# A change to a kernel

A Trainium2 kernel in raw Bass. Each change is traced through the code before it is run; then its result is given, and at the end why.

## The inputs

From the reference program:

~~~python
kernel_name = 'mk_perceiver_d1_seqx_r4_9ce5fa'
~~~

The reference program's inputs, by name, type and shape:

~~~text
x: float32 [2, 256, 256]
ctx_1024: float32 [2, 4096, 256]
L0_xattn_Wq: float32 [256, 1024]
L0_xattn_bq: float32 [1024]
L0_xattn_Wk: float32 [256, 1024]
L0_xattn_bk: float32 [1024]
L0_xattn_Wv: float32 [256, 1024]
L0_xattn_bv: float32 [1024]
L0_xattn_Wo: float32 [1024, 256]
L0_xattn_bo: float32 [256]
L0_attn_W_q: float32 [256, 256]
L0_attn_W_k: float32 [256, 256]
L0_attn_W_v: float32 [256, 256]
L0_attn_W_o: float32 [256, 256]
L0_attn_W_down_kv: float32 [256, 64]
L0_attn_W_up_k: float32 [64, 256]
L0_attn_W_up_v: float32 [64, 256]
L0_ffn_w_gate: float32 [704, 256]
L0_ffn_w_up: float32 [704, 256]
L0_ffn_w_down: float32 [256, 704]
~~~

## The kernel

This version passes the check below. Parts that the changes do not touch are left out, as marked.

~~~python
from contextlib import ExitStack
import concourse.bass as bass
from concourse import mybir
ALU = mybir.AluOpType
ACT = mybir.ActivationFunctionType
AX = mybir.AxisListType
F32 = mybir.dt.float32
F32R = mybir.dt.float32r
P = 128
def cross_attention(nc, x, ctx, Wq, bq, Wk, bk, Wv, bv, Wo, ident, y):
    B, S, D = x.shape
    CTX = ctx.shape[1]
    KT = D // P
    HD = 64
    H = Wq.shape[1] // HD
    QT = S // P
    CH = 1024
    NCH = CTX // CH
    PIECE = 512
    NP = CTX // PIECE
    PAIRS = H // 2
    STEPS = 2 * NCH
    GP = B * PAIRS
    N = GP * STEPS
    LEAD = 4
    KPP = PIECE // P
    TB = CH // (2 * P)
    SCALE = float(HD) ** -0.5
    EPS = 1e-5
    assert STEPS == NP and TB * QT == 8
    with ExitStack() as st:
        def ps(name, shape):
            return st.enter_context(nc.psum_tensor(name, shape, F32))
        def tile(name, shape, dt=F32):
            return st.enter_context(nc.sbuf_tensor(name, shape, dt))
        def sem(name):
            return st.enter_context(nc.semaphore(name))
# ... lines 38 to 40 left out
        psW = ps("psW", [P, 512])
# ... lines 42 to 51 left out
        oT = tile("oT", [P, 2, NCH, S])
# ... lines 53 to 64 left out
        prep_banks = [psT[:, 0, :], psT[:, 1, :]] + [psS[:, a, b:b + 512] for a in range(QT) for b in (0, 512)]
        negm = tile("negm", [P, 2, QT, NCH])
        lsum = tile("lsum", [P, 2, QT, NCH])
        negM = tile("negM", [P, 2 * QT])
        dif = tile("dif", [P, 2, QT, NCH])
        edif = tile("edif", [P, 2, QT, NCH])
        le = tile("le", [P, 2, QT, NCH])
        L = tile("L", [P, 2 * QT])
        rL = tile("rL", [P, 2 * QT])
        wts = tile("wts", [P, 2, QT, NCH])
        oweighed = tile("oweighed", [P, NCH, 2 * HD])
        on = tile("on", [P, QT, 2 * HD])
        o2T = tile("o2T", [P, S])
        biases = tile("biases", [P, PAIRS, 4])
        bias = tile("bias", [P, 4])
        bqT = tile("bqT", [P, H])
        bnst = tile("bnst", [P, 6])
        mv = tile("mv", [P, B * QT, 2])
        sd = tile("sd", [P, B * QT])
        epst = tile("epst", [P, 1])
        xn = prob[:, :, :].rearrange("p a (b d) -> p (a b) d", d=D)[:, 0:B * QT, :]
        s_x, s_bias, s_bo = sem("s_x"), sem("s_bias"), sem("s_bo")
        ctx_in = [sem(f"ctx_in{i}") for i in range(3)]
        khi_ok = sem("khi_ok")
        raw_k, raw_v, raw_q, wo_in = sem("raw_k"), sem("raw_v"), sem("raw_q"), sem("wo_in")
        ident_ok, const_ok = sem("ident_ok"), sem("const_ok")
        ln_step, sd_ok, xn_ok, xnT_ps, xnT_h, xnT_l = (sem(f"ln{i}") for i in range(6))
        bq8_ok, bias_ok = sem("bq8_ok"), sem("bias_ok")
        prep_ps, prep_h, prep_l = sem("prep_ps"), sem("prep_h"), sem("prep_l")
        k_ps, v_ps, kraw_ok, k_split = sem("k_ps"), sem("v_ps"), sem("kraw_ok"), sem("k_split")
        vt_ps, vraw_ok = sem("vt_ps"), sem("vraw_ok")
        v_hi, v_lo = sem("v_hi"), sem("v_lo")
        wk_ok, wv_ok, wq_ok = sem("wk_ok"), sem("wv_ok"), sem("wq_ok")
        q_ps, qraw_ok, q_ok = sem("q_ps"), sem("qraw_ok"), sem("q_ok")
# ... lines 99 to 102 left out
        post_ps, comb = sem("post_ps"), sem("comb")
        o2_ps, o2_ok, y_ps, y_ok = sem("o2_ps"), sem("o2_ok"), sem("y_ps"), sem("y_ok")
        def wait(eng, s, val):
            if isinstance(val, int) and val <= 0:
                return
            eng.wait_ge(s, val)
        def column(g):
            return g % PAIRS if isinstance(g, int) else g
        def pairs(eng, body):
            for b in range(B):
                lo = b * PAIRS
                body(lo, 0, b)
                for g in range(lo + 1, lo + PAIRS - 1):
                    body(g, g - lo, b)
                body(lo + PAIRS - 1, PAIRS - 1, b)
        def piece_of(g, c, b, s):
            if s < NP - LEAD:
                return g, c, b, s + LEAD, True
            if isinstance(g, int) and c == PAIRS - 1:
                return g + 1, 0, b + 1, s + LEAD - NP, b + 1 < B
            return g + 1, c + 1, b, s + LEAD - NP, True
        def is_first(g):
            return isinstance(g, int) and g == 0
        def is_last(g):
            return isinstance(g, int) and g == GP - 1
        def preps(g, b):
            return isinstance(g, int) and g % PAIRS == PAIRS - 1 and b + 1 < B
        def prep_at_x1(g, b, s):
            return preps(g, b) and s not in (0, 1, STEPS - 2)
# ... lines 132 to 134 left out
        def _(sp):
# ... lines 136 to 138 left out
            def load_w(g, c):
                for k, (w, s, used) in enumerate(((Wk, raw_k, wk_ok), (Wv, raw_v, wv_ok), (Wq, raw_q, wq_ok))):
                    wait(sp, used, g * (4 if w is Wq else 2))
                    sp.dma_start(wraw[:, k, :, :], w.rearrange("(t p) n -> p t n", p=P)[:, :, bass.ds(c * P, P)])\
                        .then_inc(s, 16)
# ... lines 144 to 155 left out
            def body(g, c, b):
                if not is_last(g):
                    ng, nc_, _, _, _ = piece_of(g, c, b, NP - 1)
                    load_w(ng, nc_)
                if preps(g, b):
                    for n in range(NP):
                        sp.wait_ge(prep_ps, 2 * ((b + 1) * NP + n))
                        sp.dma_start(cst[:, :, :], ctx_t[b + 1, n]).then_inc(ctx_in[0], 16)
                wait(sp, y_ps, g)
                sp.dma_start(wo[:, :], Wo[bass.ds(c * P, P), :]).then_inc(wo_in, 16)
            pairs(sp, body)
        @block.gpsimd
        def _(pool):
            pool.memset(ident[:, :], 0.0).then_inc(const_ok, 1)
            pool.memset(epst[:, :], EPS).then_inc(const_ok, 1)
            pool.wait_ge(const_ok, 2)
            pool.affine_select(out=ident[:, :], in_=ident[:, :], compare_op=ALU.not_equal, fill=1.0, base=0,
                               pattern=[[-1, P]], channel_multiplier=1).then_inc(ident_ok, 1)
            def split_w(g, k, w_s, raw, done):
                wait(pool, raw, 16 * (g + 1))
                src = wraw[:, k, :, :]
                pool.tensor_copy(w_s[:, 0, :, :], src).then_inc(done, 1)
                wait(pool, done, 2 * g + 1)
                pool.tensor_tensor(w_s[:, 1, :, :], src, w_s[:, 0, :, :].bitcast(F32), ALU.subtract)\
                    .then_inc(done, 1)
                wait(pool, done, 2 * g + 2)
            def split_wq(g):
                wait(pool, raw_q, 16 * (g + 1))
                src = wraw[:, 2, :, :].rearrange("p t (h d) -> p t h d", h=2)
                for twin in range(2):
                    pool.tensor_copy(wq_s[:, 0, :, :, twin, :], src).then_inc(wq_ok, 1)
                wait(pool, wq_ok, 4 * g + 2)
                for twin in range(2):
                    pool.tensor_tensor(wq_s[:, 1, :, :, twin, :], src, wq_s[:, 0, :, :, 0, :].bitcast(F32),
                                       ALU.subtract).then_inc(wq_ok, 1)
                wait(pool, wq_ok, 4 * g + 4)
# ... lines 192 to 209 left out
            def body(g, c, b):
                for s in range(STEPS):
                    n = g * STEPS + s
                    pg, _, _, slot, some = piece_of(g, c, b, s)
                    if s == NP - LEAD - 1 and not is_last(g):
                        wait(pool, vt_ps, n + LEAD + 1)
                        split_w(g + 1, 1, wv_s, raw_v, wv_ok)
                        wait(pool, k_ps, n + LEAD + 1)
                        split_w(g + 1, 0, wk_s, raw_k, wk_ok)
                    if s == NP - LEAD + 1 and not is_last(g):
# ... lines 220 to 225 left out
        def _(pe):
# ... lines 227 to 241 left out
            def turn(n, t):
                if t == 0:
                    wait(pe, exp_ok, 2 * n + 2)
                wait(pe, pl_ok, 4 * n + t - 1)
                for k in range(2):
                    for qt in range(QT):
                        last = pe.transpose(psT[:, t % 2, k * S + qt * P:k * S + qt * P + P],
                                            prob[:, qt, (2 * t + k) * P:(2 * t + k + 1) * P], ident[:, :])
                last.then_inc(t_ok, 1)
            def values(n, s, t):
                c, h = s // 2, s % 2
                wait(pe, pl_ok, 4 * n + t + 1)
                if t == 0:
                    wait(pe, oc_ok, n)
                if h == 0:
                    wait(pe, v_lo, n + t // 2 + 1)
                for k in range(2):
                    kt = 2 * t + k
                    w = v[:, 2 * c + kt // KPP, kt % KPP, h, :, :].rearrange("p a d -> p (a d)")
                    mm(psO[:, 0:S], w, pT_hi[:, t, k * S:(k + 1) * S], start=(kt == 0), stop=False)
                    last = mm(psO[:, 0:S], w, pT_lo[:, t, k * S:(k + 1) * S], start=False,
                              stop=(kt == 2 * TB - 1))
                last.then_inc(av_ok, 1)
            def project(w_s, w_ok, pg, slot, done):
                if slot == 0:
                    wait(pe, w_ok, 2 * pg + 2)
                for i, (a, x_) in enumerate(((0, ctxT_hi), (1, ctxT_hi), (0, ctxT_lo))):
                    for kt in range(KT):
                        last = mm(psW[:, :], w_s[:, a, kt, :], x_[:, kt, slot * PIECE:(slot + 1) * PIECE],
                                  start=(i == 0 and kt == 0), stop=(i == 2 and kt == KT - 1))
                last.then_inc(done, 1)
            def turn_v():
                for k in range(KPP):
                    last = pe.transpose(psW[:, k * P:(k + 1) * P], vraw[:, k * P:(k + 1) * P], ident[:, :])
                last.then_inc(v_ps, 1)
            def project_q(g, b):
                wait(pe, wq_ok, 4 * g + 4)
                for h in range(2):
                    for i, (a, x_) in enumerate(((0, xnT_hi), (1, xnT_hi), (0, xnT_lo))):
                        for kt in range(KT):
                            last = mm(psW[:, h * S:(h + 1) * S],
                                      wq_s[:, a, kt, h, :, :].rearrange("p a d -> p (a d)"),
                                      x_[:, kt, b * S:(b + 1) * S],
                                      start=(i == 0 and kt == 0), stop=(i == 2 and kt == KT - 1))
                last.then_inc(q_ps, 1)
            def turn_ctx(arrived, count, src, kt, dst):
                wait(pe, arrived, count)
                for k in range(KPP):
                    last = pe.transpose(dst[:, k * P:(k + 1) * P], src[:, k, kt * P:(kt + 1) * P], ident[:, :])
                last.then_inc(prep_ps, 1)
            def post(g, h, qt):
                for c in range(NCH):
                    last = pe.transpose(psW[:, c * P:(c + 1) * P], oT[:, h, c, qt * P:(qt + 1) * P], ident[:, :])
                last.then_inc(post_ps, 1)
            def turn_o(g):
                for qt in range(QT):
                    last = pe.transpose(psW[:, qt * P:(qt + 1) * P], on[:, qt, :], ident[:, :])
                last.then_inc(o2_ps, 1)
            def project_o(g):
                wait(pe, wo_in, 16 * (g + 1))
                for qt in range(QT):
                    last = mm(psW[:, qt * D:(qt + 1) * D], o2T[:, qt * P:(qt + 1) * P], wo[:, :],
                              start=True, stop=True)
                last.then_inc(y_ps, 1)
            pe.wait_ge(ident_ok, 1)
            for kt in range(KT):
                pe.wait_ge(xn_ok, B * QT)
# ... lines 309 to 320 left out
            for m in range(LEAD):
                wait(pe, prep_l, 2 * m + 2)
                wait(pe, qraw_ok, 2)
                wait(pe, v_lo, m)
                project(wv_s, wv_ok, 0, m, vt_ps)
                pe.wait_ge(vraw_ok, m + 1)
# ... lines 327 to 332 left out
            def body(g, c, b):
                for s in range(STEPS):
# ... lines 335 to 337 left out
                    if not last_step:
                        for qt in range(QT):
                            scores(n + 1, (s + 1) % STEPS, qt, g + 1 if s == STEPS - 1 else g)
                    turn(n, 0)
                    turn(n, 1)
                    if preps(g, b) and s > 0:
                        wait(pe, prep_l, 2 * ((b + 1) * NP + s))
                    elif b > 0 and isinstance(g, int) and c == 0 and s == 0:
                        wait(pe, prep_l, 2 * (b + 1) * NP)
                    elif s == 1 and not is_first(g):
                        wait(pe, comb, 8 * (g - 1) + 3)
                    elif s == 2 and not is_first(g):
                        wait(pe, comb, 8 * (g - 1) + 7)
                    elif s == 3 and not is_first(g):
                        wait(pe, o2_ok, g)
                    elif s == 4 and not is_first(g):
                        wait(pe, y_ok, g)
                    if some:
                        wait(pe, v_lo, n + LEAD)
                        project(wv_s, wv_ok, pg, slot, vt_ps)
                    turn(n, 2)
                    values(n, s, 0)
                    if some:
                        wait(pe, vraw_ok, n + LEAD + 1)
                        project(wk_s, wk_ok, pg, slot, k_ps)
                    if s in (0, 1) and not is_first(g):
                        wait(pe, oc_ok, (g - 1) * STEPS + 7 + s)
                        wait(pe, kraw_ok, n + LEAD + 1)
                        post(g - 1, s, 0)
                    if s == STEPS - 2 and not is_last(g):
                        wait(pe, kraw_ok, n + LEAD + 1)
                        project_q(g + 1, b + 1 if preps(g, b) else b)
                    if prep_at_x1(g, b, s):
                        wait(pe, kraw_ok, n + LEAD + 1)
                        turn_ctx(ctx_in[0], 16 * (3 + s + 1), cst, 0, psW)
                    turn(n, 3)
                    values(n, s, 1)
                    if some:
                        if s in (0, 1) and not is_first(g):
                            wait(pe, comb, 8 * (g - 1) + 4 * s + 1)
                        elif s == STEPS - 2:
                            wait(pe, qraw_ok, 2 * (g + 2))
                        elif prep_at_x1(g, b, s):
                            wait(pe, prep_l, 2 * ((b + 1) * NP + s) + 1)
                        else:
                            wait(pe, kraw_ok, n + LEAD + 1)
                        turn_v()
                    values(n, s, 2)
                    values(n, s, 3)
                    if s < 4 and not is_first(g):
                        wait(pe, v_lo, n + LEAD + 1)
                    if s in (0, 1) and not is_first(g):
                        post(g - 1, s, 1)
                    elif s == 2 and not is_first(g):
                        wait(pe, comb, 8 * g)
                        turn_o(g - 1)
                    elif s == 3 and not is_first(g):
                        wait(pe, o2_ok, g)
                        project_o(g - 1)
                    if preps(g, b):
                        for kt in range(1 if prep_at_x1(g, b, s) else 0, KT):
                            if kt and not prep_at_x1(g, b, s):
                                wait(pe, prep_l, 2 * ((b + 1) * NP + s) + 1)
                            elif s in (0, 1):
                                wait(pe, comb, 8 * (g - 1) + 4 * s + 3)
                            elif s == 2:
                                wait(pe, o2_ok, g)
                            elif s == 3:
                                wait(pe, y_ok, g)
                            else:
                                wait(pe, v_lo, n + LEAD + 1)
                            turn_ctx(ctx_in[0], 16 * (3 + s + 1), cst, kt, psW)
            pairs(pe, body)
            wait(pe, oc_ok, N)
            wait(pe, y_ok, GP - 1)
            wait(pe, v_lo, N)
            for k, (h, qt) in enumerate(((0, 0), (0, 1), (1, 0), (1, 1))):
                wait(pe, comb, 8 * (GP - 1) + 2 * k - 1 if k else 0)
                post(GP - 1, h, qt)
            pe.wait_ge(comb, 8 * GP)
            turn_o(GP - 1)
            pe.wait_ge(o2_ok, GP)
            project_o(GP - 1)
        @block.scalar
        def _(act):
            def split_hi(dst, src, done):
                act.activation(dst, src, ACT.Copy).then_inc(done, 1)
            def exp(n, s, qt, g):
                c, h = s // 2, s % 2
                wait(act, max_ok, 2 * n + qt + 1)
                if qt == 0:
                    wait(act, t_ok, 4 * n)
                if s == 0 and qt == 0:
                    wait(act, le_ok, g)
                act.activation(prob[:, qt, :], psS[:, qt, :], ACT.Exp, bias=negm[:, h, qt, c:c + 1],
                               accum_out=lsum[:, h, qt, c:c + 1]).then_inc(exp_ok, 1)
            def raw_k_(m, pg, slot):
                if slot == 0:
                    wait(act, bias_ok, pg + 1)
                wait(act, k_ps, m + 1)
                wait(act, k_split, 4 * (m - 1))
                act.activation(kraw[:, slot % 2, :], psW[:, :], ACT.Identity, bias=bias[:, 0:1])\
                   .then_inc(kraw_ok, 1)
            def v_raw(m):
                wait(act, vt_ps, m + 1)
                act.activation(vraw[:, :], psW[:, :], ACT.Copy).then_inc(vraw_ok, 1)
            def v_hi_(m, slot):
                wait(act, v_ps, m + 1)
                split_hi(v[:, slot, :, :, 0, :], psW[:, :].rearrange("p (k h d) -> p k h d", k=KPP, h=2), v_hi)
            def q_raw(g):
                wait(act, bias_ok, g + 1)
                wait(act, q_ps, g + 1)
                for h in range(2):
                    act.activation(qraw[:, h, :], psW[:, h * S:(h + 1) * S], ACT.Identity, scale=SCALE,
                                   bias=bias[:, 2 + h:3 + h]).then_inc(qraw_ok, 1)
            def prep_hi(count, kt, piece, src):
                wait(act, prep_ps, 2 * count + kt + 1)
                split_hi(ctxT_hi[:, kt, piece * PIECE:(piece + 1) * PIECE], src, prep_h)
            def p_hi(n, t):
                wait(act, t_ok, 4 * n + t + 1)
                wait(act, av_ok, 4 * n + t - TB + 1)
                split_hi(pT_hi[:, t, :], psT[:, t % 2, :], ph_ok)
            def o2(g):
                wait(act, o2_ps, g + 1)
                act.activation(o2T[:, :], psW[:, 0:S], ACT.Identity, bias=bias[:, 1:2])\
                   .then_inc(o2_ok, 1)
            act.wait_ge(ln_step, 2 * B * QT)
            act.wait_ge(const_ok, 2)
            act.activation(sd[:, :], mv[:, :, 1], ACT.Sqrt, bias=epst[:, 0:1]).then_inc(sd_ok, 1)
            for kt in range(KT):
# ... lines 468 to 479 left out
            def body(g, c, b):
                for s in range(STEPS):
# ... lines 482 to 495 left out
                    if prep_at_x1(g, b, s):
                        prep_hi((b + 1) * NP + s, 0, s, psW[:, :])
                    p_hi(n, 3)
                    if some:
                        v_hi_(n + LEAD, slot)
                    if not (is_last(g) and s == STEPS - 1):
                        for qt in range(QT):
                            exp(n + 1, (s + 1) % STEPS, qt, g + 1 if s == STEPS - 1 else g)
                    wait(act, av_ok, 4 * n + 4)
                    if s == 0:
                        wait(act, post_ps, 4 * g - 2)
                    if s == 1:
                        wait(act, post_ps, 4 * g)
                    act.activation(oT[:, s % 2, s // 2, :], psO[:, 0:S], ACT.Copy).then_inc(oc_ok, 1)
                    if s == 2 and not is_first(g):
                        o2(g - 1)
                    if preps(g, b):
                        for kt in range(1 if prep_at_x1(g, b, s) else 0, KT):
                            prep_hi((b + 1) * NP + s, kt, s, psW[:, :])
            pairs(act, body)
            o2(GP - 1)
        @block.vector
        def _(dve):
            def maximum(n, s, qt, g):
                c, h = s // 2, s % 2
                wait(dve, s_ok, 2 * n + qt + 1)
                dve.tensor_reduce(negm[:, h, qt, c:c + 1], psS[:, qt, :], AX.X, ALU.max, negate=True)\
                   .then_inc(max_ok, 1)
            def p_lo(n, t):
                wait(dve, ph_ok, 4 * n + t + 1)
                dve.tensor_tensor(pT_lo[:, t, :], psT[:, t % 2, :], pT_hi[:, t, :].bitcast(F32), ALU.subtract)\
                   .then_inc(pl_ok, 1)
            def v_lo_(m, slot):
                wait(dve, v_hi, m + 1)
                dve.tensor_tensor(v[:, slot, :, :, 1, :], psW[:, :].rearrange("p (k h d) -> p k h d", k=KPP, h=2),
                                  v[:, slot, :, :, 0, :].bitcast(F32), ALU.subtract).then_inc(v_lo, 1)
            def split_q(g):
                wait(dve, qraw_ok, 2 * g + 2)
                wait(dve, s_ok, 2 * STEPS * g)
                dve.tensor_copy(q_hi[:, :, :], qraw[:, :, :]).then_inc(q_ok, 1)
                wait(dve, q_ok, 2 * g + 1)
                dve.tensor_tensor(q_lo[:, :, :], qraw[:, :, :], q_hi[:, :, :].bitcast(F32), ALU.subtract)\
                   .then_inc(q_ok, 1)
            def prep_lo(count, kt, piece, src):
                wait(dve, prep_h, 2 * count + kt + 1)
                keys = slice(piece * PIECE, (piece + 1) * PIECE)
                dve.tensor_tensor(ctxT_lo[:, kt, keys], src, ctxT_hi[:, kt, keys].bitcast(F32), ALU.subtract)\
                   .then_inc(prep_l, 1)
            def weigh(g):
                v4 = lambda a: a[:, :, :, :].rearrange("p h q c -> p (h q) c")
                wide = lambda a: a[:, :].unsqueeze(2).to_broadcast([P, 2 * QT, NCH])
                wait(dve, max_ok, 2 * STEPS * (g + 1))
                dve.tensor_reduce(negM[:, :], v4(negm), AX.X, ALU.min).then_inc(negM_ok, 1)
                wait(dve, negM_ok, g + 1)
                dve.tensor_tensor(v4(dif), wide(negM), v4(negm), ALU.subtract).then_inc(dif_ok, 1)
            def weigh_end(g):
                v4 = lambda a: a[:, :, :, :].rearrange("p h q c -> p (h q) c")
                wide = lambda a: a[:, :].unsqueeze(2).to_broadcast([P, 2 * QT, NCH])
                wait(dve, edif_ok, g + 1)
                wait(dve, exp_ok, 2 * STEPS * (g + 1))
                dve.tensor_tensor(v4(le), v4(edif), v4(lsum), ALU.mult).then_inc(le_ok, 1)
                wait(dve, le_ok, g + 1)
                dve.tensor_reduce(L[:, :], v4(le), AX.X, ALU.add).then_inc(L_ok, 1)
                wait(dve, L_ok, g + 1)
                dve.reciprocal(rL[:, :], L[:, :]).then_inc(rL_ok, 1)
                wait(dve, rL_ok, g + 1)
                dve.tensor_tensor(v4(wts), v4(edif), wide(rL), ALU.mult).then_inc(wts_ok, 1)
            def combine(g, k):
                h, qt = k // QT, k % QT
                base = 8 * g + 2 * k
                wait(dve, post_ps, 4 * g + k + 1)
                if k == 0:
                    wait(dve, wts_ok, g + 1)
                    wait(dve, o2_ps, g)
                wait(dve, comb, base)
                dve.tensor_tensor(oweighed[:, :, :], psW[:, :].rearrange("p (c d) -> p c d", c=NCH),
                                  wts[:, h, qt, :].unsqueeze(2).to_broadcast([P, NCH, 2 * HD]), ALU.mult)\
                   .then_inc(comb, 1)
                wait(dve, comb, base + 1)
                dve.tensor_reduce(on[:, qt, h * HD:(h + 1) * HD],
                                  oweighed[:, :, :].rearrange("p c (a d) -> p d (c a)", a=2), AX.X, ALU.add)\
                   .then_inc(comb, 1)
            def add_y(g, b):
                wait(dve, y_ps, g + 1)
                wait(dve, y_ok, g)
                rows = y[:, b * QT:(b + 1) * QT, :].rearrange("p q d -> p (q d)")
                dve.tensor_tensor(rows, psW[:, :], rows, ALU.add).then_inc(y_ok, 1)
            def take_bias(g, c):
                wait(dve, kraw_ok, STEPS * g)
                wait(dve, o2_ok, g - 1)
                dve.tensor_scalar(bias[:, :].unsqueeze(1), biases[:, bass.ds(c, 1), :], 1.0, None, ALU.mult)\
                   .then_inc(bias_ok, 1)
            dve.wait_ge(s_x, 16)
# ... lines 589 to 604 left out
            dve.tensor_scalar(biases[:, :, 2:4], bqT[:, :].rearrange("p (a h) -> p a h", h=2), SCALE, None,
                              ALU.mult).then_inc(bq8_ok, 1)
            dve.wait_ge(bq8_ok, 1)
            take_bias(0, 0)
# ... lines 609 to 616 left out
            def body(g, c, b):
                for s in range(STEPS):
# ... lines 619 to 629 left out
                    p_lo(n, 0)
                    p_lo(n, 1)
                    if more:
                        maximum(n + 1, (s + 1) % STEPS, 1, g)
                    p_lo(n, 2)
                    if s in (0, 1) and not is_first(g):
                        combine(g - 1, 2 * s)
                    if s == STEPS - 2 and not is_last(g):
                        split_q(g + 1)
                    if prep_at_x1(g, b, s):
                        prep_lo((b + 1) * NP + s, 0, s, psW[:, :])
                    p_lo(n, 3)
                    if some:
                        v_lo_(n + LEAD, slot)
                    if s in (0, 1) and not is_first(g):
                        combine(g - 1, 2 * s + 1)
                    if s == 3 and not is_first(g):
                        add_y(g - 1, b - 1 if isinstance(g, int) and c == 0 else b)
                    if s == NP - LEAD - 1:
                        take_bias(g + 1, piece_of(g, c, b, NP - 1)[1])
                    if preps(g, b):
                        for kt in range(1 if prep_at_x1(g, b, s) else 0, KT):
                            prep_lo((b + 1) * NP + s, kt, s, psW[:, :])
            pairs(dve, body)
            for k in range(2 * QT):
                combine(GP - 1, k)
            add_y(GP - 1, B - 1)
def self_attention_and_ffn(nc, W_q, W_k, W_v, W_o, W_down_kv, W_up_k, W_up_v, bo, w_gate, w_up, w_down, ident, y,
                           out):
    D = W_q.shape[0]
    KT = D // P
    R = y.shape[1]
    QT = 2
    B = R // QT
    S = QT * P
    H = 16
    HD = D // H
    HPT = P // HD
    DL = W_down_kv.shape[1]
    DECAY = 0.01
    EPS = 1e-5
    U = B * H
    F = w_gate.shape[0]
    BLOCK = 16
    FT = (F + P - 1) // P
    FH = FT // 2
    LASTF = F - (FT - 1) * P
    WCH = FH * D
    DCH = F
    CHUNKS = 6
    OPS = 10
    NG = 12
    WPU = 2
    rows_of = lambda j: min(P, F - j * P)
    with ExitStack() as st:
        def ps(name, shape):
            return st.enter_context(nc.psum_tensor(name, shape, F32))
        def tile(name, shape, dt=F32):
            return st.enter_context(nc.sbuf_tensor(name, shape, dt))
        def sem(name):
            return st.enter_context(nc.semaphore(name))
# ... lines 691 to 717 left out
        oT = tile("sa_oT", [P, KT, R * P])
# ... lines 719 to 764 left out
        at = {key: n for n, key in enumerate(plan)}
        def weight_rows(c):
            if c < 4:
                return win[:, c // 2, FH * (c % 2):FH * (c % 2) + FH, :].rearrange("p j d -> p (j d)")
            return wdn[:, c - 4, :]
        def quantized_at(c):
            return OPS * (c + 1)
        def turns_at(i):
            for c in range(CHUNKS):
                if i in (5 * c + 7, 5 * c + 8):
                    return 2 * c + i - (5 * c + 7)
            return None
        block = st.enter_context(nc.Block())
        @block.sync
        def _(sp):
            sp.dma_start(bot[:, :], bo.rearrange("(o n) -> o n", o=1).to_broadcast([P, D])).then_inc(bo_in, 16)
            for i, a in enumerate((W_k, W_v, W_q)):
                sp.dma_start(w[:, i, :, :], a.rearrange("(t p) n -> p t n", p=P)).then_inc(w_in[i], 16)
# ... lines 783 to 800 left out
        def _(pool):
            pool.memset(win[:, :, FT - 1, :], 0.0).then_inc(zero_ok, 1)
            pool.memset(epst[:, :], EPS).then_inc(const, 1)
            pool.memset(hm[:, :], 1.0).then_inc(const, 1)
            pool.iota(rel[:, :, :], [[P, QT], [-1, S]], base=0, channel_multiplier=1,
                      allow_small_or_imprecise_dtypes=True).then_inc(const, 1)
            pool.wait_ge(const, 3)
            pool.affine_select(out=hm[:, :], in_=hm[:, :], compare_op=ALU.is_ge, fill=0.0, base=0,
                               pattern=[[-HD, HPT]], channel_multiplier=1).then_inc(masks, 1)
            pool.wait_ge(masks, 1)
            pool.affine_select(out=hm[:, :], in_=hm[:, :], compare_op=ALU.is_ge, fill=0.0, base=HD - 1,
                               pattern=[[HD, HPT]], channel_multiplier=-1).then_inc(masks, 1)
        @block.tensor
        def _(pe):
            mm = pe.matmul
            def step(key, emit):
                n = at[key]
                if n >= 2:
                    pe.wait_ge(proj_ok, n - 1)
                emit(psP[:, n % 2, :]).then_inc(proj_ps, 1)
            def turn_x(kt):
                def emit(dst):
                    for r in range(R):
                        last = pe.transpose(dst[:, r * P:(r + 1) * P], xn[:, r, kt * P:(kt + 1) * P], ident[:, :])
                    return last
                return emit
            def product(pairs):
                def emit(dst):
                    for i, (a, b) in enumerate(pairs):
                        last = mm(dst[0:a.shape[1], 0:b.shape[1]], a, b, start=(i == 0),
                                  stop=(i == len(pairs) - 1))
                    return last
                return emit
            def rows_of_v(half):
                def emit(dst):
                    for j in range(2):
                        r = 2 * half + j
                        last = mm(dst[:, j * D:(j + 1) * D], latT[:, r * P:(r + 1) * P], wu[:, 1, :],
                                  start=True, stop=True)
                    return last
                return emit
            cols = lambda d: slice(d * P, (d + 1) * P)
            pe.wait_ge(xn_ok, R)
            for kt in range(KT):
                step(("x", kt), turn_x(kt))
            pe.wait_ge(proj_ok, at[("x", 1)] + 1)
            pe.wait_ge(w_in[0], 16)
            pe.wait_ge(w_in[1], 16)
# ... lines 849 to 853 left out
            pe.wait_ge(w_in[4], 16)
            pe.wait_ge(proj_ok, at[("kv", 1)] + 1)
            step(("lat", 0), product([(wd[:, kt, :], kvT[:, kt, :]) for kt in range(KT)]))
            pe.wait_ge(w_in[5], 16)
            pe.wait_ge(w_in[6], 16)
            pe.wait_ge(proj_ok, at[("lat", 0)] + 1)
            for d in range(KT):
                step(("k", d), product([(wu[:, 0, cols(d)], latT[:, :])]))
            for half in range(2):
                step(("v", half), rows_of_v(half))
            def scores(u):
                b, h = u // H, u % H
                if u == 0:
                    pe.wait_ge(proj_ok, at[("k", 1)] + 1)
                if b == 0:
                    pe.wait_ge(qm_ok, h + 1)
# ... lines 870 to 876 left out
            def turn(u):
                pe.wait_ge(exp_ok, 2 * (u + 1))
                if u >= 2:
                    pe.wait_ge(pT_ok, u - 1)
                for kt in range(KT):
                    for qt in range(QT):
                        last = pe.transpose(psT[:, u % 2, kt, qt * P:(qt + 1) * P],
                                            pr[:, u % 2, qt, kt * P:(kt + 1) * P], ident[:, :])
                last.then_inc(t_ok, 1)
            def values(u):
                b, h = u // H, u % H
                if u == 0:
                    pe.wait_ge(proj_ok, len(plan))
                pe.wait_ge(pT_ok, u + 1)
                for qt in range(QT):
                    for kt in range(KT):
                        last = mm(psO[:, b, qt, h * HD:(h + 1) * HD], pT[:, u % 2, kt, qt * P:(qt + 1) * P],
                                  vr[:, b * KT + kt, h * HD:(h + 1) * HD], start=(kt == 0), stop=(kt == KT - 1))
                last.then_inc(av_ok, 1)
# ... lines 896 to 940 left out
            def turn_xq(half):
                pe.wait_ge(xq_ok, half + 1)
                for kt in range(KT):
                    for j in range(2):
                        r = 2 * half + j
                        last = pe.transpose(psX[:, half, (KT * kt + j) * P:(KT * kt + j + 1) * P],
                                            xnf[:, r, kt * P:(kt + 1) * P], ident[:, :])
                last.then_inc(xt_ps, 1)
            def gate_up(r):
                pe.wait_ge(xt_ok, r // 2 + 1)
                if r == 0:
                    pe.wait_ge(x1_ok, R + 2)
                else:
                    pe.wait_ge(gu_free, r)
                for m, dst in enumerate((psG, psU)):
                    for c0, c1 in ((0, 512), (512, F)):
                        for kt in range(KT):
                            last = mm(dst[:, c0:c1], xqT[:, kt, r * P:(r + 1) * P], wgT[:, m, kt, c0:c1],
                                      start=(kt == 0), stop=(kt == KT - 1))
                last.then_inc(gu_ps, 1)
# ... lines 961 to 986 left out
        def _(act):
# ... lines 988 to 993 left out
            act.activation(rel[:, :, :], relf[:, :, :], ACT.Exp, scale=-DECAY).then_inc(decay_a, 1)
            def copy_out(key, dst, width=512, rows=P):
                n = at[key]
                act.wait_ge(proj_ps, n + 1)
                act.activation(dst, psP[0:rows, n % 2, 0:width], ACT.Copy).then_inc(proj_ok, 1)
            for kt in range(KT):
                copy_out(("x", kt), xnT[:, kt, :])
# ... lines 1001 to 1044 left out
            for kt in range(KT):
                act.wait_ge(out_ps, kt + 1)
                act.activation(oT[:, kt, :], psP[:, kt, :], ACT.Copy).then_inc(out_ok, 1)
            for half in range(2):
                act.wait_ge(fstat_ok, 4 * half + 4)
# ... lines 1050 to 1078 left out
        def _(dve):
            dve.wait_ge(bo_in, 16)
            for r in range(R):
                dve.tensor_tensor(y[:, r, :], y[:, r, :], bot[:, :], ALU.add).then_inc(x1_ok, 1)
            for r in range(R):
                dve.wait_ge(x1_ok, r + 1)
# ... lines 1085 to 1095 left out
            dve.wait_ge(decay_a, 2)
            dve.tensor_scalar(decay[:, :, :], rel[:, :, :], float(D) ** -0.5, None, ALU.mult).then_inc(decay_ok, 1)
            dve.wait_ge(masks, 2)
            for h in range(H):
                dve.wait_ge(proj_ok, at[("q", h // HPT)] + 1)
                dve.tensor_scalar(qm[:, h, :], qT[:, h // HPT, :], hm[:, h % HPT:h % HPT + 1], None, ALU.mult)\
                   .then_inc(qm_ok, 1)
            dve.wait_ge(decay_ok, 1)
            I32 = mybir.dt.int32
            def quantize(op, src, a, m, amax, rs, done):
# ... lines 1106 to 1110 left out
                if op == 0:
                    dve.tensor_reduce(amax, blocks(src), AX.X, ALU.max, apply_absolute_value=True).then_inc(done, 1)
                elif op == 1:
                    dve.tensor_scalar(amax, amax, 1.0 / 6.0, 1e-12, ALU.mult, ALU.max).then_inc(done, 1)
                elif op == 2:
                    dve.tensor_scalar(rs, amax, 1.0 + 2.0 ** -23, None, ALU.mult).then_inc(done, 1)
                elif op == 3:
                    dve.reciprocal(rs, rs).then_inc(done, 1)
                elif op == 4:
                    dve.tensor_tensor(blocks(a), blocks(src), wide(rs), ALU.mult).then_inc(done, 1)
                elif op == 5:
                    dve.tensor_scalar(m.bitcast(I32), a.bitcast(I32), 0x7F800000, None, ALU.bitwise_and)\
                       .then_inc(done, 1)
                elif op == 6:
                    dve.tensor_scalar(m, m, 1.0, 1.5 * 2.0 ** 22, ALU.max, ALU.mult).then_inc(done, 1)
                elif op == 7:
                    dve.tensor_tensor(a, a, m, ALU.add).then_inc(done, 1)
                elif op == 8:
                    dve.tensor_tensor(a, a, m, ALU.subtract).then_inc(done, 1)
                else:
                    dve.tensor_tensor(blocks(src), blocks(a), wide(amax), ALU.mult).then_inc(done, 1)
            def weight_op(i):
                c, op = i // OPS, i % OPS
                if i == 0:
                    dve.wait_ge(wg_in, 32)
                if i == 2 * OPS:
                    dve.wait_ge(wu_in, 32)
                if i == 4 * OPS:
                    dve.wait_ge(wd_in, 16)
                if i:
                    dve.wait_ge(wq, i)
                quantize(op, weight_rows(c), wa, wm, wamax, wrs, wq)
# ... lines 1143 to 1163 left out
            for half in range(2):
                dve.wait_ge(out_ps, KT + half + 1)
                rows = y[:, 2 * half:2 * half + 2, :]
                dve.tensor_tensor(rows, psS[:, half, :, :], rows, ALU.add).then_inc(x1_ok, 1)
            links = [0]
            def linked():
                if links[0]:
                    dve.wait_ge(chain, links[0])
                links[0] += 1
            def quantize_now(src):
                for op in range(OPS - 1):
                    linked()
                    quantize(op, src, fa, fm, famax, frs, chain)
                dve.wait_ge(chain, links[0])
            def normalize(half):
                for r in (2 * half, 2 * half + 1):
                    dve.wait_ge(x1_ok, R + half + 1)
                    if r:
                        dve.wait_ge(fstat_ok, 2 * r)
                    dve.bn_stats(bnst[:, :], y[:, r, :]).then_inc(fstat_ok, 1)
                    dve.wait_ge(fstat_ok, 2 * r + 1)
                    dve.bn_aggr(mv[:, r, :], bnst[:, :]).then_inc(fstat_ok, 1)
# ... lines 1186 to 1202 left out
            def finish(r):
                dve.wait_ge(d_ps, r + 1)
                dve.tensor_tensor(res[:, r, :], psD[:, r % 2, 0, :], y[:, r, :], ALU.add).then_inc(res_ok, 1)
            for r in range(R):
                i = r % 2
                e = eg[:, i, :]
                dve.wait_ge(eg_ok, r + 1)
                if r >= 2:
                    dve.wait_ge(hT_ps, 2 * (r - 1))
                dve.tensor_tensor(hh[:, i, :], psU[:, 0:F], e, ALU.mult).then_inc(gu_free, 1)
                dve.wait_ge(gu_free, r + 1)
                quantize_now(hh[:, i, :])
# ... lines 1215 to 1219 left out
def perceiver_layer(nc, x, ctx, xWq, xbq, xWk, xbk, xWv, xbv, xWo, xbo, W_q, W_k, W_v, W_o, W_down_kv, W_up_k,
                    W_up_v, w_gate, w_up, w_down, out):
    B, S, D = x.shape
    with nc.sbuf_tensor("ident", [P, P], F32) as ident, nc.sbuf_tensor("y", [P, B * S // P, D], F32) as y:
        cross_attention(nc, x, ctx, xWq, xbq, xWk, xbk, xWv, xbv, xWo, ident, y)
        self_attention_and_ffn(nc, W_q, W_k, W_v, W_o, W_down_kv, W_up_k, W_up_v, xbo, w_gate, w_up, w_down, ident, y,
                               out)
_INS = ['x', 'ctx_1024', 'L0_xattn_Wq', 'L0_xattn_bq', 'L0_xattn_Wk', 'L0_xattn_bk', 'L0_xattn_Wv', 'L0_xattn_bv',
        'L0_xattn_Wo', 'L0_xattn_bo', 'L0_attn_W_q', 'L0_attn_W_k', 'L0_attn_W_v', 'L0_attn_W_o',
        'L0_attn_W_down_kv', 'L0_attn_W_up_k', 'L0_attn_W_up_v', 'L0_ffn_w_gate', 'L0_ffn_w_up', 'L0_ffn_w_down']
def kernel(**inputs):
# ... lines 1231 to 1236 left out
    for name in _INS:
        a = _np.ascontiguousarray(inputs[name])
        arrays[f"in_{name}_dram"] = a
        args.append(nc.dram_tensor(f"in_{name}_dram", a.shape, _mybir.dt.from_np(a.dtype), kind="ExternalInput").ap())
    shape = inputs["x"].shape
    args.append(nc.dram_tensor("out_0_dram", shape, _mybir.dt.float32, kind="ExternalOutput").ap())
# ... lines 1243 to 1246 left out
~~~

## The check

Each version is built for the chip and then run in the instruction-level simulator with its race detector on. The run must end, and the outputs must be finite and agree with the reference within bounds. A version can fail by a data race, a semaphore race, a deadlock, NaN or inf, wrong values, a read of memory that it has not written, or a refusal by the build. The simulator fills memory that was never written with NaN and refuses most reads of bytes that still belong to an earlier tile. The race detector takes semaphore waits and drains, with what follows from them, as order. Queue order serves between TensorE's matmuls and transposes, except in the row-tile case below; on another engine it does not order a compute instruction's write after an earlier compute instruction's read, whatever the distance. It also counts as data races, when nothing orders them, two engines on one PSUM bank and 32-partition quadrant, reads included; two matmuls from different row tiles of one tiling mode into one bank and quadrant; and two Pool instructions in which different Q7 cores both read or both write the same 16 partitions, the cores being counted from each operand's start partition. A wait on an engine's compute instruction covers its earlier compute instructions. Most reads of SBUF or PSUM bytes last written under another tensor's name are refused, padding included.

## Change 1, to the kernel above

~~~diff
--- before.py
+++ after.py
@@ -72,7 +72,8 @@
         L = tile("L", [P, 2 * QT])
         rL = tile("rL", [P, 2 * QT])
         wts = tile("wts", [P, 2, QT, NCH])
-        oweighed = tile("oweighed", [P, NCH, 2 * HD])
+        oweighed = tile("oweighed", [P, QT, NCH, HD])
+        fold = tile("fold", [P, HD])
         on = tile("on", [P, QT, 2 * HD])
         o2T = tile("o2T", [P, S])
         biases = tile("biases", [P, PAIRS, 4])
@@ -87,7 +88,7 @@
         ctx_in = [sem(f"ctx_in{i}") for i in range(3)]
         khi_ok = sem("khi_ok")
         raw_k, raw_v, raw_q, wo_in = sem("raw_k"), sem("raw_v"), sem("raw_q"), sem("wo_in")
-        ident_ok, const_ok = sem("ident_ok"), sem("const_ok")
+        ident_ok, const_ok, fold_ok = sem("ident_ok"), sem("const_ok"), sem("fold_ok")
         ln_step, sd_ok, xn_ok, xnT_ps, xnT_h, xnT_l = (sem(f"ln{i}") for i in range(6))
         bq8_ok, bias_ok = sem("bq8_ok"), sem("bias_ok")
         prep_ps, prep_h, prep_l = sem("prep_ps"), sem("prep_h"), sem("prep_l")
@@ -171,6 +172,11 @@
             pool.wait_ge(const_ok, 2)
             pool.affine_select(out=ident[:, :], in_=ident[:, :], compare_op=ALU.not_equal, fill=1.0, base=0,
                                pattern=[[-1, P]], channel_multiplier=1).then_inc(ident_ok, 1)
+            pool.wait_ge(ident_ok, 1)
+            for half in range(2):
+                pool.tensor_copy(fold[half * HD:(half + 1) * HD, :],
+                                 ident[half * HD:(half + 1) * HD, half * HD:(half + 1) * HD]).then_inc(fold_ok, 1)
+            pool.wait_ge(fold_ok, 2)
             def split_w(g, k, w_s, raw, done):
                 wait(pool, raw, 16 * (g + 1))
                 src = wraw[:, k, :, :]
@@ -289,9 +295,14 @@
                 for k in range(KPP):
                     last = pe.transpose(dst[:, k * P:(k + 1) * P], src[:, k, kt * P:(kt + 1) * P], ident[:, :])
                 last.then_inc(prep_ps, 1)
-            def post(g, h, qt):
-                for c in range(NCH):
-                    last = pe.transpose(psW[:, c * P:(c + 1) * P], oT[:, h, c, qt * P:(qt + 1) * P], ident[:, :])
+            def post(g, h):
+                if g == 0:
+                    wait(pe, fold_ok, 2)
+                for qt in range(QT):
+                    for c in range(NCH):
+                        at = (qt * NCH + c) * HD
+                        last = mm(psW[:, at:at + HD], oT[:, h, c, qt * P:(qt + 1) * P], fold[:, :],
+                                  start=True, stop=True)
                 last.then_inc(post_ps, 1)
             def turn_o(g):
                 for qt in range(QT):
@@ -345,9 +356,9 @@
                     elif b > 0 and isinstance(g, int) and c == 0 and s == 0:
                         wait(pe, prep_l, 2 * (b + 1) * NP)
                     elif s == 1 and not is_first(g):
-                        wait(pe, comb, 8 * (g - 1) + 3)
+                        wait(pe, comb, 4 * (g - 1) + 1)
                     elif s == 2 and not is_first(g):
-                        wait(pe, comb, 8 * (g - 1) + 7)
+                        wait(pe, comb, 4 * (g - 1) + 3)
                     elif s == 3 and not is_first(g):
                         wait(pe, o2_ok, g)
                     elif s == 4 and not is_first(g):
@@ -363,7 +374,7 @@
                     if s in (0, 1) and not is_first(g):
                         wait(pe, oc_ok, (g - 1) * STEPS + 7 + s)
                         wait(pe, kraw_ok, n + LEAD + 1)
-                        post(g - 1, s, 0)
+                        post(g - 1, s)
                     if s == STEPS - 2 and not is_last(g):
                         wait(pe, kraw_ok, n + LEAD + 1)
                         project_q(g + 1, b + 1 if preps(g, b) else b)
@@ -374,7 +385,7 @@
                     values(n, s, 1)
                     if some:
                         if s in (0, 1) and not is_first(g):
-                            wait(pe, comb, 8 * (g - 1) + 4 * s + 1)
+                            wait(pe, comb, 4 * (g - 1) + 2 * s + 1)
                         elif s == STEPS - 2:
                             wait(pe, qraw_ok, 2 * (g + 2))
                         elif prep_at_x1(g, b, s):
@@ -384,12 +395,10 @@
                         turn_v()
                     values(n, s, 2)
                     values(n, s, 3)
-                    if s < 4 and not is_first(g):
+                    if s in (2, 3) and not is_first(g):
                         wait(pe, v_lo, n + LEAD + 1)
-                    if s in (0, 1) and not is_first(g):
-                        post(g - 1, s, 1)
-                    elif s == 2 and not is_first(g):
-                        wait(pe, comb, 8 * g)
+                    if s == 2 and not is_first(g):
+                        wait(pe, comb, 4 * g)
                         turn_o(g - 1)
                     elif s == 3 and not is_first(g):
                         wait(pe, o2_ok, g)
@@ -399,7 +408,7 @@
                             if kt and not prep_at_x1(g, b, s):
                                 wait(pe, prep_l, 2 * ((b + 1) * NP + s) + 1)
                             elif s in (0, 1):
-                                wait(pe, comb, 8 * (g - 1) + 4 * s + 3)
+                                wait(pe, v_lo, n + LEAD + 1)
                             elif s == 2:
                                 wait(pe, o2_ok, g)
                             elif s == 3:
@@ -411,10 +420,10 @@
             wait(pe, oc_ok, N)
             wait(pe, y_ok, GP - 1)
             wait(pe, v_lo, N)
-            for k, (h, qt) in enumerate(((0, 0), (0, 1), (1, 0), (1, 1))):
-                wait(pe, comb, 8 * (GP - 1) + 2 * k - 1 if k else 0)
-                post(GP - 1, h, qt)
-            pe.wait_ge(comb, 8 * GP)
+            post(GP - 1, 0)
+            wait(pe, comb, 4 * (GP - 1) + 1)
+            post(GP - 1, 1)
+            pe.wait_ge(comb, 4 * GP)
             turn_o(GP - 1)
             pe.wait_ge(o2_ok, GP)
             project_o(GP - 1)
@@ -503,9 +512,9 @@
                             exp(n + 1, (s + 1) % STEPS, qt, g + 1 if s == STEPS - 1 else g)
                     wait(act, av_ok, 4 * n + 4)
                     if s == 0:
-                        wait(act, post_ps, 4 * g - 2)
+                        wait(act, post_ps, 2 * g - 1)
                     if s == 1:
-                        wait(act, post_ps, 4 * g)
+                        wait(act, post_ps, 2 * g)
                     act.activation(oT[:, s % 2, s // 2, :], psO[:, 0:S], ACT.Copy).then_inc(oc_ok, 1)
                     if s == 2 and not is_first(g):
                         o2(g - 1)
@@ -560,21 +569,20 @@
                 dve.reciprocal(rL[:, :], L[:, :]).then_inc(rL_ok, 1)
                 wait(dve, rL_ok, g + 1)
                 dve.tensor_tensor(v4(wts), v4(edif), wide(rL), ALU.mult).then_inc(wts_ok, 1)
-            def combine(g, k):
-                h, qt = k // QT, k % QT
-                base = 8 * g + 2 * k
-                wait(dve, post_ps, 4 * g + k + 1)
-                if k == 0:
+            def combine(g, h):
+                base = 4 * g + 2 * h
+                wait(dve, post_ps, 2 * g + h + 1)
+                if h == 0:
                     wait(dve, wts_ok, g + 1)
                     wait(dve, o2_ps, g)
                 wait(dve, comb, base)
-                dve.tensor_tensor(oweighed[:, :, :], psW[:, :].rearrange("p (c d) -> p c d", c=NCH),
-                                  wts[:, h, qt, :].unsqueeze(2).to_broadcast([P, NCH, 2 * HD]), ALU.mult)\
-                   .then_inc(comb, 1)
+                rows = lambda a: a.rearrange("p q c d -> p (q c) d")
+                dve.tensor_tensor(rows(oweighed[:, :, :, :]), psW[:, :].rearrange("p (c d) -> p c d", d=HD),
+                                  wts[:, h, :, :].rearrange("p q c -> p (q c)").unsqueeze(2)
+                                  .to_broadcast([P, QT * NCH, HD]), ALU.mult).then_inc(comb, 1)
                 wait(dve, comb, base + 1)
-                dve.tensor_reduce(on[:, qt, h * HD:(h + 1) * HD],
-                                  oweighed[:, :, :].rearrange("p c (a d) -> p d (c a)", a=2), AX.X, ALU.add)\
-                   .then_inc(comb, 1)
+                dve.tensor_reduce(on[:, :, h * HD:(h + 1) * HD], oweighed[:, :, :, :].rearrange("p q c d -> p q d c"),
+                                  AX.X, ALU.add).then_inc(comb, 1)
             def add_y(g, b):
                 wait(dve, y_ps, g + 1)
                 wait(dve, y_ok, g)
@@ -633,7 +641,7 @@
                         maximum(n + 1, (s + 1) % STEPS, 1, g)
                     p_lo(n, 2)
                     if s in (0, 1) and not is_first(g):
-                        combine(g - 1, 2 * s)
+                        combine(g - 1, s)
                     if s == STEPS - 2 and not is_last(g):
                         split_q(g + 1)
                     if prep_at_x1(g, b, s):
@@ -641,8 +649,6 @@
                     p_lo(n, 3)
                     if some:
                         v_lo_(n + LEAD, slot)
-                    if s in (0, 1) and not is_first(g):
-                        combine(g - 1, 2 * s + 1)
                     if s == 3 and not is_first(g):
                         add_y(g - 1, b - 1 if isinstance(g, int) and c == 0 else b)
                     if s == NP - LEAD - 1:
@@ -651,8 +657,8 @@
                         for kt in range(1 if prep_at_x1(g, b, s) else 0, KT):
                             prep_lo((b + 1) * NP + s, kt, s, psW[:, :])
             pairs(dve, body)
-            for k in range(2 * QT):
-                combine(GP - 1, k)
+            for h in range(2):
+                combine(GP - 1, h)
             add_y(GP - 1, B - 1)
 def self_attention_and_ffn(nc, W_q, W_k, W_v, W_o, W_down_kv, W_up_k, W_up_v, bo, w_gate, w_up, w_down, ident, y,
                            out):
~~~

### Trace

1. The diff, in order.
- `oweighed` becomes `[P, QT, NCH, HD]`; a new F32 tile `fold [P, HD]`; a new semaphore `fold_ok`.
- Pool: waits `ident_ok`, copies two blocks of `ident` into `fold`, waits `fold_ok` 2.
- PE `post(g, h)`: matmuls against `fold` for both `qt` into psW, one `post_ps` increment.
- PE body: `comb` waits rescaled at s = 1, s = 2 and before `turn_v`; the second post removed; the `v_lo` wait limited to s in (2, 3); `turn_o` waits `comb` 4g; `turn_ctx` at s 0/1 waits `v_lo`; tail rewritten.
- ACT: `post_ps` waits before the oT copy become 2g-1 and 2g.
- DVE: `combine(g, h)` covers both `qt`; the second call per step removed; tail has two calls.

2. Sizes. The old code viewed psW's 512 columns as `(c d)` with c=NCH against `[P, NCH, 2 * HD]`, so NCH = 4, STEPS = 8, QT = 2. New `oweighed` has 2*4*64 = 512 floats, as 4*128 before. `fold` adds 256 bytes per partition; the total cannot be formed from the printed lines, and the growth is small.

3. Does `fold` hold the right matrix, completely written? half 0 copies `ident[0:64, 0:64]`, half 1 `ident[64:128, 64:128]`. Thus fold[64a+d, d] = 1 and all 128 partitions are written under the name `fold`. The copies start at partitions 0 and 64.

4. Can Pool cores race there? The second copy, counted from start partition 64, has cores 0-3 on bytes that `affine_select` wrote with cores 4-7. The Trainium skill's GPSIMD page says consecutive Pool instructions are no barrier between cores. `pool.wait_ge(ident_ok, 1)` supplies the order. The two copies use disjoint partitions for both reads and writes, and `pool.wait_ge(fold_ok, 2)` separates them from the later full-partition `split_w` instructions. `fold_ok` has exactly two increments and is only waited at 2, so completion in either order is harmless.

5. Is the matmul legal, and does it compute the former sum? lhsT is `oT[:, h, c, qt*P:...]`, [128, 128] F32; rhs is [128, 64] F32; out is [128, 64] F32 in PSUM. The last `at` is (1*4+3)*64 = 448, ending at 512: one 2 KiB bank. `project_o` already pairs F32 `o2T` with `wo`; the SP queue loads `wo` without a cast. oT's partitions are `(a d)` from `w = v[...].rearrange("p a d -> p (a d)")`, so out[q, d] = oT[d, q] + oT[64+d, q]. This is the sum over a that the old reduce took.

6. Does `start=True` eight times in one bank damage results? The Trainium skill's PSUM page says `first_mm` clears bits over the bank, not data, and overwrites its own output. Each product is a complete one-matmul group, so nothing later accumulates. All 512 columns are fresh.

7. Does `post` see ready inputs? For g-1 = 0 both calls wait `fold_ok` 2. At g = 1, s = 0 the wait is `oc_ok` 7: steps 0 to 6 are copied, including the even ones that make h = 0. At s = 1 it is 8, including step 7 for h = 1. `kraw_ok` n+5 shows ACT finished with psW's K product.

8. `combine` shapes. psW as `(c d)` with d=64 gives [P, 8, 64], index qt*4+c. `wts[:, h, :, :]` merged `(q c)` has the same order, being contiguous, and is broadcast to [P, 8, 64]. The reduce input is [P, 2, 64, 4] with c innermost; the output `on[:, :, h*HD:...]` is [P, 2, 64]. Three free dimensions fit the 4-D tensor layout. Only one tensor input is in PSUM.

9. `comb` counts, base 4g+2h. For g = 0: the h = 0 multiply gives 1, its reduce 2; for h = 1 they give 3 and 4. During step s of g = 1 `turn_v` waits 4*0+2s+1, namely 1 then 3: just the multiply that reads psW. For g = 2 the numbers are 5 and 7. `turn_o(g-1)` waits 4g, so all reduces into `on` are done.

10. Is psW overwritten early now that the second post and its wait are gone? After step 0, psW last held `turn_v`. At step 1 the new `comb` wait 4(g-1)+1 alone would not cover `v_lo_`, since that follows the multiply. But `wait(pe, v_lo, n + LEAD)` precedes `project`: with g = 1, s = 1, n = 9 it asks for 13, and step 8 produces v_lo number 8+4+1 = 13. `v_lo_` waits `v_hi`, so ACT's read is covered too. Step 2 is covered likewise.

11. With `preps`, `turn_ctx` at s 0/1, kt = 0, follows `turn_v` in the same step and now waits `v_lo` n+LEAD+1, the count of that step's subtraction. At kt ≥ 1 the `prep_l` wait applies. s = 2 and 3 retain their `v_lo` wait before `turn_o` and `project_o`. The bank always has an ordered owner.

12. SBUF reuse on DVE. h = 1 waits `comb` at 4g+2 before overwriting `oweighed`; the next g waits 4g. The wait on base+1 covers the multiply's read of `wts`, so a later `weigh_end` write follows a proven completion. `on` is rewritten at h = 0 only after `wait(dve, o2_ps, g)`, which covers `turn_o(g-1)`.

13. oT reuse. ACT at s = 0 of g overwrites h = 0, c = 0 and waits `post_ps` 2g-1: for g = 1, count 1, `post(0, 0)`. At s = 1 it waits 2, `post(0, 1)`. At g = 2 the counts are 3 and 4. Values at or below zero are skipped for g = 0.

14. Could these waits deadlock? In step 0 of g = 1 PE issues turn 2 and `post` before the `comb` wait. DVE reaches `combine` after p_lo 2, needing turn 2, `post_ps` 1, `wts_ok` 1 and `comb` 0. PE's turn 3 before the `comb` wait needs `pl_ok` 4n+2, given by p_lo 1. `values(n, s, 1)` needs the same. ACT's oT copy follows `post` in PE order. No cycle.

15. Tail: `post(GP-1, 0)` after `v_lo` N, `y_ok` GP-1 and `oc_ok` N. `post(GP-1, 1)` waits 4(GP-1)+1, the first multiply done. `turn_o` waits 4GP, reached by the second reduce. DVE runs h = 0 and 1 matching `post_ps` 2GP-1 and 2GP.

16. The left-out parts of `body` might contain further counts of `comb` or `post_ps`; nothing is assumed about them. On the printed lines every rescaled count agrees. The riskiest access is step 1's `project` into psW after the dropped post, closed by `wait(pe, v_lo, n + LEAD)`. The forecast is a pass.

Verdict before the run: it passes the check (chance of passing: 88 in 100).

### Result

The version passed the check. It also gave the right result on a Trainium2 chip.

## Why change 1 passed

A near version failed with a data race:

~~~text
RaceCondition: Serialization hazard (Pool instruction with Q7 core 0 reading SBUF partitions 64-79 then Pool instruction with Q7 core 4 reading SBUF partitions 64-79): the earlier instruction is Pool instruction #10 and engine Pool is only synchronized with Pool instructions through #8 when the current instruction issues; two Q7 cores both reading, or both writing, the same 16 SBUF partitions at the same time can corrupt data and hang the Pool engine (seen on trn2 hardware). Make the Pool engine wait for the earlier instruction's completion before it issues the current one.
Earlier instruction:
[cut]
~~~

From that version to this one:

~~~diff
--- before.py
+++ after.py
@@ -177,4 +177,5 @@
                 pool.tensor_copy(fold[half * HD:(half + 1) * HD, :],
                                  ident[half * HD:(half + 1) * HD, half * HD:(half + 1) * HD]).then_inc(fold_ok, 1)
+            pool.wait_ge(fold_ok, 2)
             def split_w(g, k, w_s, raw, done):
                 wait(pool, raw, 16 * (g + 1))
~~~

The easiest place to break is the Pool queue after the new copies. The second `tensor_copy` takes `ident[half * HD:(half + 1) * HD, ...]` at start partition 64. Q7 cores are counted from the operand's start, so core 0 reads partitions 64-79. A later Pool instruction starting at partition 0, such as `split_w`'s copy of `wraw`, has core 4 reading 64-79. The buffers differ, so no data dependency exists.

The near version omits `pool.wait_ge(fold_ok, 2)`. Its message names core 0, then core 4, reading partitions 64-79. Pool instruction #10 is likely the second copy, because no other printed Pool operand starts at 64. The later instruction is likely the first full-partition split; it is not named, and its call site is left out. The wait holds it until both copies have finished.

The deciding rule comes from the message: two Q7 cores must not both read the same 16 partitions unordered. The Trainium skill's GPSIMD page adds that consecutive Pool instructions are no barrier between cores. In the kernel before the change, the printed Pool instructions all start at partition 0.

Elsewhere, `wait(pe, v_lo, n + LEAD)` guards psW after the second post was removed, and the rescaled `comb` and `post_ps` counts match their increments.

The trace in hindsight. The forecast was right. Step 4 decided it: it counts cores from start partition 64 and names `pool.wait_ge(fold_ok, 2)` as separating the copies from `split_w`. The near version's race confirms that wait is needed. Steps 9, 10, 13 and 15 recount correctly: `comb` 1 and 3 for g = 1, `v_lo` 13 at n = 9, `post_ps` 2g-1 and 2g, tail 2GP-1 and 2GP. Step 14 rested partly on left-out lines, since the calls of `weigh_end` that raise `wts_ok` are not printed; step 5 relied on `mm` and the type of `wo`, also unprinted. The pass settles both for this version, and the chip gave the right result.

To carry over. When a change adds Pool instructions whose operands start at a partition other than 0, check for a completion wait between them and neighbouring Pool instructions that use the same 16 partitions from another core, even when they touch different tensors.
